# First raw Bass version of the two-layer GNN with residual norms: on-chip counting sort by node block, edge-softmax layers, norm pass and hyperbolic aggregation

A Trainium2 kernel in raw Bass, reviewed for correctness before it was run.

## The reference

~~~python
import numpy as np
import jax
import jax.numpy as jnp
def _softmax(x, axis=-1):
    return jax.nn.softmax(x, axis=axis)
def _gelu(x):
    return jax.nn.gelu(x, approximate=True)
def _silu(x):
    return jax.nn.silu(x)
def _sigmoid(x):
    return jax.nn.sigmoid(x)
def _layernorm(x, axis=-1, eps=1e-05):
    m = jnp.mean(x, axis=axis, keepdims=True)
    v = jnp.var(x, axis=axis, keepdims=True)
    return (x - m) / jnp.sqrt(v + eps)
def _scatter_add(tgt, idx, src, axis=0):
    return tgt.at[idx].add(src)
def _segment_sum(src, seg, n):
    return jax.ops.segment_sum(src, seg, n)
kernel_name = 'mk_gnn_resnorm_d2_gnn_r32_43eabe'
def setup_inputs(seed: int=0):
    np.random.seed(seed)
    _w = jnp.asarray
    def _rec_inputs():
        import jax
        import jax.numpy as jnp
        _gk = jax.random.key(seed)
        x = -0.000202 + 1 * jax.random.normal(jax.random.fold_in(_gk, 1), (50000, 128), jnp.float32)
        src = jax.random.randint(jax.random.fold_in(_gk, 2), (50000,), 0, 50000, jnp.int32)
        dst = jax.random.randint(jax.random.fold_in(_gk, 3), (50000,), 0, 50000, jnp.int32)
        _o = jnp.argsort(dst, stable=True)
        src = src[_o]
        dst = dst[_o]
        edge_attr_128 = -4.21973e-05 + 0.999841 * jax.random.normal(jax.random.fold_in(_gk, 12), (50000, 128), jnp.float32)
        edge_weight = jax.random.uniform(jax.random.fold_in(_gk, 13), (50000,), jnp.float32, 0.0, 0.0624999)
        return (x, src, dst, edge_attr_128, edge_weight)
    x, src, dst, edge_attr_128, edge_weight = _rec_inputs()
    def _L0_gnn_setup():
        import jax, jax.numpy as jnp
        import numpy as np
        N_NODES = 50000
        N_EDGES = 18750
        D = 128
        NEG_SLOPE = (1.0 / 8.0 + 1.0 / 3.0) / 2.0
        def _layer(h, efeat, src, dst, W1, b1, W2, b2, W3, b3):
            m = (h[src] + efeat) @ W1 + b1
            score = jnp.sum(h[dst] * m, axis=-1)
            smax = jax.ops.segment_max(score, dst, num_segments=N_NODES)
            smax = jnp.where(jnp.isfinite(smax), smax, 0.0)
            w = jnp.exp(score - smax[dst])
            denom = jax.ops.segment_sum(w, dst, num_segments=N_NODES)
            wsum = jax.ops.segment_sum(w[:, None] * m, dst, num_segments=N_NODES)
            neigh = wsum / jnp.maximum(denom, 1e-30)[:, None]
            deg = jax.ops.segment_sum(jnp.ones_like(score), dst, num_segments=N_NODES)
            self_msg = h @ W2 + b2
            iso_msg = h @ W3 + b3
            self_msg = jnp.where((deg == 0)[:, None], iso_msg, self_msg)
            x = self_msg + neigh
            return jnp.where(x >= 0, x, x * NEG_SLOPE)
        key = jax.random.key(seed)
        ks = jax.random.split(key, 16)
        inp = {'node_feats': jax.random.normal(ks[0], (N_NODES, D), dtype=jnp.float32), 'edge_feats': jax.random.normal(ks[1], (N_EDGES, D), dtype=jnp.float32), 'src': jax.random.randint(ks[2], (N_EDGES,), 0, N_NODES, dtype=jnp.int32), 'dst': jax.random.randint(ks[3], (N_EDGES,), 0, N_NODES, dtype=jnp.int32)}
        scale = 1.0 / np.sqrt(D)
        i = 4
        for l in range(2):
            for w in (1, 2, 3):
                inp[f'W{w}_l{l}'] = jax.random.uniform(ks[i], (D, D), jnp.float32, -scale, scale)
                i += 1
                inp[f'b{w}_l{l}'] = jnp.zeros((D,), jnp.float32)
        return inp
    _L0_gnn_all = _L0_gnn_setup()
    _L0_gnn_in = {k: v for k, v in _L0_gnn_all.items() if k in ('W1_l0', 'b1_l0', 'W2_l0', 'b2_l0', 'W3_l0', 'b3_l0', 'W1_l1', 'b1_l1', 'W2_l1', 'b2_l1', 'W3_l1', 'b3_l1')}
    del _L0_gnn_all
    def _L1_gnn_setup():
        import jax, jax.numpy as jnp
        import numpy as np
        N = 50000
        D = 128
        E = 25000
        C = 1.0
        MIN_NORM = 1e-15
        PROJ_EPS = 0.004
        def _artanh(y):
            return jnp.arctanh(jnp.clip(y, -1.0 + 1e-07, 1.0 - 1e-07))
        key = jax.random.key(seed)
        k1, k2, k3, k4 = jax.random.split(key, 4)
        x = 0.05 * jax.random.normal(k1, (N, D), dtype=jnp.float32)
        edge_row = jax.random.randint(k2, (E,), 0, N, dtype=jnp.int32)
        edge_col = jax.random.randint(k3, (E,), 0, N, dtype=jnp.int32)
        edge_w = jax.random.uniform(k4, (E,), dtype=jnp.float32) / 16.0
        return {'x': x, 'edge_w': edge_w, 'edge_row': edge_row, 'edge_col': edge_col}
    _L1_gnn_all = _L1_gnn_setup()
    _L1_gnn_in = {k: v for k, v in _L1_gnn_all.items() if k in ()}
    del _L1_gnn_all
    return {'x': x, 'src': src, 'dst': dst, 'edge_attr_128': edge_attr_128, 'edge_weight': edge_weight, 'L0_gnn_W1_l0': _L0_gnn_in['W1_l0'], 'L0_gnn_b1_l0': _L0_gnn_in['b1_l0'], 'L0_gnn_W2_l0': _L0_gnn_in['W2_l0'], 'L0_gnn_b2_l0': _L0_gnn_in['b2_l0'], 'L0_gnn_W3_l0': _L0_gnn_in['W3_l0'], 'L0_gnn_b3_l0': _L0_gnn_in['b3_l0'], 'L0_gnn_W1_l1': _L0_gnn_in['W1_l1'], 'L0_gnn_b1_l1': _L0_gnn_in['b1_l1'], 'L0_gnn_W2_l1': _L0_gnn_in['W2_l1'], 'L0_gnn_b2_l1': _L0_gnn_in['b2_l1'], 'L0_gnn_W3_l1': _L0_gnn_in['W3_l1'], 'L0_gnn_b3_l1': _L0_gnn_in['b3_l1']}
def reference(x, src, dst, edge_attr_128, edge_weight, L0_gnn_W1_l0, L0_gnn_b1_l0, L0_gnn_W2_l0, L0_gnn_b2_l0, L0_gnn_W3_l0, L0_gnn_b3_l0, L0_gnn_W1_l1, L0_gnn_b1_l1, L0_gnn_W2_l1, L0_gnn_b2_l1, L0_gnn_W3_l1, L0_gnn_b3_l1):
    import jax
    import jax.numpy as jnp
    def _L0_gnn_ref(node_feats, edge_feats, src, dst, W1_l0, b1_l0, W2_l0, b2_l0, W3_l0, b3_l0, W1_l1, b1_l1, W2_l1, b2_l1, W3_l1, b3_l1):
        import jax, jax.numpy as jnp
        import numpy as np
        N_NODES = 50000
        N_EDGES = 18750
        D = 128
        NEG_SLOPE = (1.0 / 8.0 + 1.0 / 3.0) / 2.0
        def _layer(h, efeat, src, dst, W1, b1, W2, b2, W3, b3):
            m = (h[src] + efeat) @ W1 + b1
            score = jnp.sum(h[dst] * m, axis=-1)
            smax = jax.ops.segment_max(score, dst, num_segments=N_NODES)
            smax = jnp.where(jnp.isfinite(smax), smax, 0.0)
            w = jnp.exp(score - smax[dst])
            denom = jax.ops.segment_sum(w, dst, num_segments=N_NODES)
            wsum = jax.ops.segment_sum(w[:, None] * m, dst, num_segments=N_NODES)
            neigh = wsum / jnp.maximum(denom, 1e-30)[:, None]
            deg = jax.ops.segment_sum(jnp.ones_like(score), dst, num_segments=N_NODES)
            self_msg = h @ W2 + b2
            iso_msg = h @ W3 + b3
            self_msg = jnp.where((deg == 0)[:, None], iso_msg, self_msg)
            x = self_msg + neigh
            return jnp.where(x >= 0, x, x * NEG_SLOPE)
        h = _layer(node_feats, edge_feats, src, dst, W1_l0, b1_l0, W2_l0, b2_l0, W3_l0, b3_l0)
        h = _layer(h, edge_feats, src, dst, W1_l1, b1_l1, W2_l1, b2_l1, W3_l1, b3_l1)
        return h
    def _L1_gnn_ref(x, edge_w, edge_row, edge_col):
        import jax, jax.numpy as jnp
        import numpy as np
        N = 50000
        D = 128
        E = 25000
        C = 1.0
        MIN_NORM = 1e-15
        PROJ_EPS = 0.004
        def _artanh(y):
            return jnp.arctanh(jnp.clip(y, -1.0 + 1e-07, 1.0 - 1e-07))
        sqrt_c = jnp.float32(np.sqrt(C))
        pn = jnp.maximum(jnp.linalg.norm(x, axis=-1, keepdims=True), MIN_NORM)
        x_tangent = _artanh(sqrt_c * pn) / (sqrt_c * pn) * x
        msgs = edge_w[:, None] * x_tangent[edge_col]
        support_t = jax.ops.segment_sum(msgs, edge_row, num_segments=N)
        un = jnp.maximum(jnp.linalg.norm(support_t, axis=-1, keepdims=True), MIN_NORM)
        y = jnp.tanh(sqrt_c * un) / (sqrt_c * un) * support_t
        yn = jnp.maximum(jnp.linalg.norm(y, axis=-1, keepdims=True), MIN_NORM)
        maxnorm = (1.0 - PROJ_EPS) / sqrt_c
        return jnp.where(yn > maxnorm, y / yn * maxnorm, y)
    x = _layernorm(x + _L0_gnn_ref(x, edge_attr_128, src, dst, L0_gnn_W1_l0, L0_gnn_b1_l0, L0_gnn_W2_l0, L0_gnn_b2_l0, L0_gnn_W3_l0, L0_gnn_b3_l0, L0_gnn_W1_l1, L0_gnn_b1_l1, L0_gnn_W2_l1, L0_gnn_b2_l1, L0_gnn_W3_l1, L0_gnn_b3_l1), axis=-1)
    x = _layernorm(x + _L1_gnn_ref(x, edge_weight, src, dst), axis=-1)
    return x
_drawn_inputs = setup_inputs
def setup_inputs(seed=0):
    import zlib
    import numpy as np
    out = dict(_drawn_inputs(seed))
    spreads = {'L0_gnn_b1_l0': (0.0, 0.1),
     'L0_gnn_b2_l0': (0.0, 0.1),
     'L0_gnn_b3_l0': (0.0, 0.322),
     'L0_gnn_b1_l1': (0.0, 0.1),
     'L0_gnn_b2_l1': (0.0, 0.1),
     'L0_gnn_b3_l1': (0.0, 0.1)}
    factors = {'edge_weight': 4.764}
    for name, (base, spread) in spreads.items():
        noise = np.random.default_rng([zlib.crc32(name.encode()), seed]).standard_normal(out[name].shape)
        drawn = base * np.exp(spread * noise) if base else spread * noise
        out[name] = jnp.asarray(drawn.astype(out[name].dtype))
    for name, factor in factors.items():
        out[name] = (out[name] * factor).astype(out[name].dtype)
    return out
~~~

## The kernel

A first version; none has passed the check yet.

The kernel groups the edges by 128-node block with a counting sort built from one-hot matmuls. It does this once by `dst` for the two attention layers and once by `src` for the hyperbolic aggregation, and scatters compact records to DRAM. Each stage then walks a list of at most 781 (block, record tile) items, keeping a running softmax or a running sum per node while the block stays the same. Norms use only Vector-engine arithmetic: a bit-trick reciprocal square root with four Newton steps, with polynomials for small arguments of artanh and tanh. Within each stage, ordering is by explicit semaphores with register-valued waits inside per-engine loops.

~~~python
import numpy as np
from contextlib import ExitStack
import concourse.bass as bass
from concourse import mybir
F32, BF16, I32 = mybir.dt.float32, mybir.dt.bfloat16, mybir.dt.int32
ALU = mybir.AluOpType
ACT = mybir.ActivationFunctionType
AX = mybir.AxisListType
P = 128
N = 50000
E = 50000
NB = -(-N // P)
NPAD = NB * P
KC = 392
EPAD = P * KC
TAIL = E - (P - 1) * KC
ITEMS = NB + NB - 1
IC = -(-ITEMS // P)
FILL_KEY = float(NPAD)
SLOPE = (1.0 / 8.0 + 1.0 / 3.0) / 2.0
EPS = 1e-5
MASKED = -1.0e30
M_NONE = -1.0e29
XW = 132
class Chain:
    def __init__(self, eng, sem, per_turn=0, turn=None):
        self.eng, self.sem, self.per_turn, self.turn, self.n = eng, sem, per_turn, turn, 0
    def __call__(self, ins, alone=False):
        self.n += 1
        ins.then_inc(self.sem, 1)
        if alone:
            self.eng.wait_ge(self.sem, 1)
        self.eng.wait_ge(self.sem, self.n if self.turn is None else self.turn * self.per_turn + self.n)
    def end(self):
        assert self.turn is None or self.n == self.per_turn, (self.n, self.per_turn)
def rsqrt_steps(nc, link, out, v, t1, t2):
    vi, oi = v.bitcast(I32), out.bitcast(I32)
    link(nc.vector.tensor_scalar(oi, vi, 1, None, ALU.arith_shift_right))
    link(nc.vector.tensor_scalar(oi, oi, -1, 0x5F3759DF, ALU.mult, ALU.add))
    for _ in range(4):
        link(nc.vector.tensor_tensor(t1, out, out, ALU.mult))
        link(nc.vector.tensor_tensor(t2, t1, v, ALU.mult))
        link(nc.vector.tensor_scalar(t1, t2, -0.5, 1.5, ALU.mult, ALU.add))
        link(nc.vector.tensor_tensor(out, out, t1, ALU.mult))
def even_poly_steps(nc, link, out, x2, coefficients, t1):
    link(nc.vector.tensor_scalar(out, x2, coefficients[-1], coefficients[-2], ALU.mult, ALU.add))
    for c in coefficients[-3::-1]:
        link(nc.vector.tensor_tensor(t1, out, x2, ALU.mult))
        link(nc.vector.tensor_scalar(out, t1, c, None, ALU.add))
ARTANH_C = [1.0 / (2 * k + 1) for k in range(6)]
TANH_C = [1.0, -1 / 3, 2 / 15, -17 / 315, 62 / 2835, -1382 / 155925]
def build(nc, x, src, dst, ea, ew, W1a, b1a, W2a, b2a, W3a, b3a, W1b, b1b, W2b, b2b, W3b, b3b, out):
    dram = lambda name, shape, dt: nc.dram_tensor(name, shape, dt, kind="Internal").ap()
    xpad = dram("xpad", [NPAD, P], F32)
    h1 = dram("h1", [NPAD, P], F32)
    h2 = dram("h2", [NPAD, P], F32)
    xtab = dram("xtab", [NPAD, XW], F32)
    outpad = dram("outpad", [NPAD, P], F32)
    sorted_recs = {"dst": dram("dst_sorted", [EPAD, 4], F32), "src": dram("src_sorted", [EPAD, 4], F32)}
    item_tab = {"dst": dram("dst_items", [P * IC, 2], I32), "src": dram("src_items", [P * IC, 2], I32)}
    lay = [(W1a, b1a, W2a, b2a, W3a, b3a), (W1b, b1b, W2b, b2b, W3b, b3b)]
    ctx = ExitStack()
    with ctx:
        sb = lambda name, shape, dt: ctx.enter_context(nc.sbuf_tensor(name, shape, dt))
        pb = lambda name, shape, dt: ctx.enter_context(nc.psum_tensor(name, shape, dt))
        sem = lambda name: ctx.enter_context(nc.semaphore(name))
        ident = sb("ident", [P, P], F32)
        identb = sb("identb", [P, P], BF16)
        iota_n = sb("iota_n", [P, P], F32)
        iota_b = sb("iota_b", [P, KC], F32)
        below = sb("below", [P, P], BF16)
        notbelow = sb("notbelow", [P, P], BF16)
        onesb = sb("onesb", [P, P], BF16)
        zrow = sb("zrow", [NPAD - N, P], F32)
        s_const = sem("s_const")
        s_const0 = sem("s_const0")
        s_cp = sem("s_cp")
        with nc.Block() as block:
            @block.gpsimd
            def _(pool):
                pool.memset(ident[:, :], 0.0).then_inc(s_const0, 1)
                pool.memset(identb[:, :], 0.0).then_inc(s_const0, 1)
                pool.memset(onesb[:, :], 1.0).then_inc(s_const0, 1)
                pool.memset(zrow[:, :], 0.0).then_inc(s_const0, 1)
                pool.iota(iota_n[:, :], pattern=[[1, P]], base=0, channel_multiplier=0,
                          allow_small_or_imprecise_dtypes=True).then_inc(s_const, 1)
                pool.iota(iota_b[:, :], pattern=[[1, KC]], base=0, channel_multiplier=0,
                          allow_small_or_imprecise_dtypes=True).then_inc(s_const, 1)
                pool.wait_ge(s_const0, 4)
                for m in (ident, identb):
                    pool.affine_select(out=m[:, :], in_=m[:, :], compare_op=ALU.not_equal, fill=1.0,
                                       base=0, pattern=[[-1, P]], channel_multiplier=1).then_inc(s_const, 1)
                pool.affine_select(out=below[:, :], in_=onesb[:, :], compare_op=ALU.is_gt, fill=0.0,
                                   base=0, pattern=[[1, P]], channel_multiplier=-1).then_inc(s_const, 1)
                pool.affine_select(out=notbelow[:, :], in_=onesb[:, :], compare_op=ALU.is_ge, fill=0.0,
                                   base=0, pattern=[[-1, P]], channel_multiplier=1).then_inc(s_const, 1)
                pool.wait_ge(s_const, 6)
            @block.sync
            def _(sp):
                sp.dma_start(xpad[0:N, :], x).then_inc(s_cp, 16)
                sp.wait_ge(s_const0, 4)
                sp.dma_start(xpad[N:NPAD, :], zrow[:, :]).then_inc(s_cp, 16)
                sp.wait_ge(s_cp, 32)
        tables = {}
        for kind, key_in, oth_in in (("dst", dst, src), ("src", src, dst)):
            tables[kind] = counting_sort(nc, ctx, kind, key_in, oth_in, ew, sorted_recs[kind], item_tab[kind],
                                         iota_b, below, notbelow, onesb)
        for l, (hin, hout) in enumerate(((xpad, h1), (h1, h2))):
            layer(nc, l, hin, hout, ea, sorted_recs["dst"], item_tab["dst"], tables["dst"], lay[l],
                  ident, identb, iota_n)
        norm_pass(nc, xpad, h2, xtab)
        last_stage(nc, xtab, outpad, sorted_recs["src"], item_tab["src"], tables["src"], iota_n)
        s_final = sem("s_final")
        with nc.Block() as block:
            @block.sync
            def _(sp):
                sp.dma_start(out, outpad[0:N, :]).then_inc(s_final, 16)
                sp.wait_ge(s_final, 16)
def counting_sort(nc, outer, kind, key_in, oth_in, ew, recs_out, items_out, iota_b, below, notbelow, onesb):
    keep = outer.enter_context(nc.sbuf_tensor(f"{kind}_keep", [P, P * IC], F32))
    base = outer.enter_context(nc.sbuf_tensor(f"{kind}_base", [P, P * IC], F32))
    ctx = ExitStack()
    with ctx:
        sb = lambda name, shape, dt: ctx.enter_context(nc.sbuf_tensor(f"{kind}_{name}", shape, dt))
        pb = lambda name, shape, dt: ctx.enter_context(nc.psum_tensor(f"{kind}_{name}", shape, dt))
        sem = lambda name: ctx.enter_context(nc.semaphore(f"{kind}_{name}"))
        ints = sb("ints", [P, 2, KC], I32)
        blk_i = sb("blk_i", [P, KC], I32)
        blk = sb("blk", [P, KC], F32)
        rank = sb("rank", [P, KC], F32)
        third = sb("third", [P, KC], F32)
        recs = sb("recs", [P, KC, 4], F32)
        oh = sb("oh", [P, 4, KC], BF16)
        scr = sb("scr", [P, KC], F32)
        counts = sb("counts", [P, KC], F32)
        off = sb("off", [P, KC], F32)
        ones = sb("ones", [P, KC], F32)
        offsel = sb("offsel", [P, 4], F32)
        pos = sb("pos", [P, 4], I32)
        rec4 = sb("rec4", [P, 4, 4], F32)
        tile_i = sb("tile_i", [P, KC], I32)
        last_item = sb("last_item", [P, KC], F32)
        item_id = sb("item_id", [P, IC], F32)
        item_blk = sb("item_blk", [P, IC], F32)
        item_rows = sb("item_rows", [P, IC, 2], I32)
        item_f = sb("item_f", [P, IC, 2], F32)
        rows_bc = sb("rows_bc", [P, P * IC, 2], I32)
        bank = [pb(f"bank{i}", [P, 512], F32) for i in range(2)]
        s_load, s_fill, s_iota, s_dve = sem("load"), sem("fill"), sem("iota"), sem("dve")
        s_keys, s_oh, s_cnt, s_rank, s_total = sem("keys"), sem("oh"), sem("cnt"), sem("rank"), sem("total")
        s_pos, s_rec, s_off = sem("pos"), sem("rec"), sem("off")
        s_sc = [sem(f"sc{i}") for i in range(4)]
        s_items, s_itab, s_bc = sem("items"), sem("itab"), sem("bc")
        with nc.Block() as block:
            @block.gpsimd
            def _(pool):
                pool.memset(ints[:, 0, :], NPAD).then_inc(s_fill, 1)
                pool.memset(ints[:, 1, :], 0).then_inc(s_fill, 1)
                if kind == "src":
                    pool.memset(third[:, :], 0.0).then_inc(s_fill, 1)
                else:
                    pool.iota(third[:, :], pattern=[[1, KC]], base=0, channel_multiplier=KC,
                              allow_small_or_imprecise_dtypes=True).then_inc(s_fill, 1)
                pool.iota(item_id[:, :], pattern=[[1, IC]], base=0, channel_multiplier=IC,
                          allow_small_or_imprecise_dtypes=True).then_inc(s_iota, 1)
                def turn(c):
                    for j in range(4):
                        pool.wait_ge(s_pos, 1)
                        pool.wait_ge(s_pos, c + j + 1)
                        pool.wait_ge(s_rec, c + j + 1)
                        pool.indirect_dma_start(
                            out=recs_out, out_offset=bass.IndirectOffsetOnAxis(ap=pos[:, j:j + 1], axis=0),
                            in_=rec4[:, j, :], in_offset=None, bounds_check=last_row, oob_is_err=False,
                        ).then_inc(s_sc[j], 16)
                last_row = pool.to_reg(EPAD - 1)
                with pool.Fori(0, KC // 4) as q:
                    turn(q * 4)
                for j in range(4):
                    pool.wait_ge(s_sc[j], 16 * KC // 4)
            @block.sync
            def _(sp):
                sp.wait_ge(s_fill, 3)
                for n, a in enumerate((key_in, oth_in)):
                    sp.dma_start(ints[0:P - 1, n, :], a[0:(P - 1) * KC].rearrange("(p c) -> p c", c=KC)).then_inc(s_load, 16)
                    sp.dma_start(ints[P - 1:P, n, 0:TAIL], a[(P - 1) * KC:E].rearrange("(p c) -> p c", c=TAIL)).then_inc(s_load, 16)
                if kind == "src":
                    sp.dma_start(third[0:P - 1, :], ew[0:(P - 1) * KC].rearrange("(p c) -> p c", c=KC)).then_inc(s_load, 16)
                    sp.dma_start(third[P - 1:P, 0:TAIL], ew[(P - 1) * KC:E].rearrange("(p c) -> p c", c=TAIL)).then_inc(s_load, 16)
                sp.wait_ge(s_items, 1)
                sp.dma_start(items_out.rearrange("(p c) t -> p c t", c=IC), item_rows[:, :, :]).then_inc(s_itab, 16)
                sp.wait_ge(s_itab, 16)
                sp.dma_start(rows_bc[:, :, :],
                             items_out.rearrange("(o c) t -> o c t", o=1).to_broadcast([P, P * IC, 2])).then_inc(s_bc, 16)
            @block.vector
            def _(dve):
                link = Chain(dve, s_dve)
                dve.wait_ge(s_load, 96 if kind == "src" else 64)
                link(nc.vector.tensor_scalar(blk_i[:, :], ints[:, 0, :], 7, None, ALU.arith_shift_right))
                link(nc.vector.tensor_copy(blk[:, :], blk_i[:, :]))
                link(nc.vector.memset(recs[:, :, :], 0.0))
                link(nc.vector.tensor_copy(recs[:, :, 0], ints[:, 0, :]))
                link(nc.vector.tensor_copy(recs[:, :, 1], ints[:, 1, :]))
                link(nc.vector.tensor_copy(recs[:, :, 2], third[:, :]))
                if kind == "dst":
                    link(nc.vector.tensor_scalar(rank[:, :], third[:, :], float(E), None, ALU.is_lt))
                    link(nc.vector.tensor_tensor(recs[:, :, 2], third[:, :], rank[:, :], ALU.mult))
                nc.vector.memset(ones[:, :], 1.0).then_inc(s_keys, 1)
                def onehot(c, j):
                    nc.vector.tensor_scalar(oh[:, j, :], iota_b[:, :], blk[:, bass.ds(c, 1)], None,
                                            ALU.is_equal).then_inc(s_oh, 1)
                def take_rank(c, j):
                    dve.wait_ge(s_cnt, c + 1)
                    nc.vector.scalar_tensor_tensor(scr[:, :], iota_b[:, :], blk[:, bass.ds(c, 1)],
                                                   bank[j % 2][:, 0:KC], ALU.is_equal, ALU.mult,
                                                   accum_out=rank[:, bass.ds(c, 1)]).then_inc(s_rank, 1)
                nc.vector.memset(oh[:, :, :], 0.0).then_inc(s_rank, 2)
                dve.wait_ge(s_keys, 1)
                dve.wait_ge(s_rank, 2)
                with dve.Fori(0, KC // 4) as q:
                    c = q * 4
                    for j in range(4):
                        onehot(c + j, j)
                        take_rank(c + j, j)
                dve.wait_ge(s_total, 1)
                link(nc.vector.tensor_copy(counts[:, :], bank[1][:, 0:KC]))
                link(nc.vector.tensor_tensor_scan(off[:, :], ones[:, :], counts[:, :], 0.0, ALU.mult, ALU.add))
                link(nc.vector.tensor_copy(tile_i[:, :], off[:, :]))
                link(nc.vector.tensor_scalar(tile_i[:, :], tile_i[:, :], 7, None, ALU.arith_shift_right))
                link(nc.vector.tensor_tensor(last_item[:, :], tile_i[:, :], iota_b[:, :], ALU.add))
                link(nc.vector.tensor_tensor(off[:, :], off[:, :], counts[:, :], ALU.subtract))
                dve.wait_ge(s_iota, 1)
                for j in range(IC):
                    link(nc.vector.tensor_scalar(scr[:, 0:NB], last_item[:, 0:NB], item_id[:, j:j + 1], None,
                                                 ALU.is_lt, ALU.add, accum_out=item_blk[:, j:j + 1]))
                link(nc.vector.tensor_scalar(item_f[:, :, 0], item_blk[:, :], float(P), None, ALU.mult))
                link(nc.vector.tensor_tensor(item_f[:, :, 1], item_id[:, :], item_blk[:, :], ALU.subtract))
                link(nc.vector.tensor_scalar(item_f[:, :, 1], item_f[:, :, 1], float(P), None, ALU.mult))
                nc.vector.tensor_copy(item_rows[:, :, :], item_f[:, :, :]).then_inc(s_items, 1)
                with dve.Fori(0, KC // 4) as q:
                    c = q * 4
                    for j in range(4):
                        nc.vector.scalar_tensor_tensor(scr[:, :], iota_b[:, :], blk[:, bass.ds(c + j, 1)],
                                                       off[:, :], ALU.is_equal, ALU.mult,
                                                       accum_out=offsel[:, j:j + 1]).then_inc(s_off, 1)
                        dve.wait_ge(s_off, c + j + 1)
                        nc.vector.tensor_tensor(pos[:, j:j + 1], offsel[:, j:j + 1], rank[:, bass.ds(c + j, 1)],
                                                ALU.add).then_inc(s_pos, 1)
                        nc.vector.tensor_copy(rec4[:, j, :], recs[:, bass.ds(c + j, 1), :].rearrange("p a b -> p (a b)")).then_inc(s_rec, 1)
                    for j in range(4):
                        dve.wait_ge(s_sc[j], q * 16 + 16)
                dve.wait_ge(s_bc, 16)
                link(nc.vector.tensor_copy(base[:, :], rows_bc[:, :, 0]))
                link(nc.vector.memset(keep[:, 0:1], 0.0))
                link(nc.vector.tensor_tensor(keep[:, 1:], base[:, 1:], base[:, :P * IC - 1], ALU.is_equal))
            @block.tensor
            def _(pe):
                mm = lambda c, w, j, **k: nc.tensor.matmul(bank[c][:, 0:KC], w[:, :], oh[:, j, :], skip_group_check=True, **k)
                pe.wait_ge(s_rank, 2)
                mm(0, onesb, 2, start=True, stop=True)
                mm(1, onesb, 3, start=True, stop=True)
                with pe.Fori(0, KC // 4) as q:
                    c = q * 4
                    for j in range(4):
                        pe.wait_ge(s_oh, c + j + 1)
                        pe.wait_ge(s_rank, c + j + 1)
                        mm(j % 2, notbelow, (j - 2) % 4, start=False, stop=True)
                        mm(j % 2, onesb, (j - 1) % 4, start=False, stop=True)
                        mm(j % 2, below, j, start=False, stop=True).then_inc(s_cnt, 1)
                pe.wait_ge(s_rank, KC + 2)
                mm(1, notbelow, 3, start=False, stop=True).then_inc(s_total, 1)
    return keep, base
def layer(nc, l, hin, hout, ea, recs, items, tables, weights, ident, identb, iota_n):
    keep, base = tables
    W1, b1, W2, b2, W3, b3 = weights
    ctx = ExitStack()
    with ctx:
        sb = lambda name, shape, dt: ctx.enter_context(nc.sbuf_tensor(f"l{l}_{name}", shape, dt))
        pb = lambda name, shape, dt: ctx.enter_context(nc.psum_tensor(f"l{l}_{name}", shape, dt))
        sem = lambda name: ctx.enter_context(nc.semaphore(f"l{l}_{name}"))
        w1 = sb("w1", [P, P], F32)
        w1t = sb("w1t", [P, P], F32)
        w23 = sb("w23", [P, 2, P], F32)
        w2 = sb("w2", [P, P], F32)
        b1col = sb("b1col", [P, 1], F32)
        b1bc = sb("b1bc", [P, P], F32)
        brow = sb("brow", [P, 3, P], F32)
        b23 = sb("b23", [P, 2, P], F32)
        rec = sb("rec", [P, 4], F32)
        idx = sb("idx", [P, 2], I32)
        hb = sb("hb", [P, P], F32)
        hs = sb("hs", [P, P], F32)
        ev = sb("ev", [P, P], F32)
        g = sb("g", [P, P], F32)
        loc = sb("loc", [P, 1], F32)
        pen = sb("pen", [P, P], BF16)
        hT = sb("hT", [P, P], F32)
        qT = sb("qT", [P, P], F32)
        gT = sb("gT", [P, P], F32)
        w = sb("w", [P, P], F32)
        wT = sb("wT", [P, P], F32)
        acc = sb("acc", [P, P], F32)
        accn = sb("accn", [P, P], F32)
        accT = sb("accT", [P, P], F32)
        A = sb("A", [P, 2, P], F32)
        pre = sb("pre", [P, P], F32)
        o = sb("o", [P, P], F32)
        st = sb("st", [P, 16], F32)
        col = {n: st[:, k:k + 1] for k, n in enumerate(
            ("M", "L", "Mold", "mx", "Mn", "nMn", "alpha", "Lnew", "ka", "inv", "has", "t"))}
        pT, pQ, pA, pS, pW, pG, pN = [pb(f"p{k}", [P, 512], F32) for k in range(7)]
        names = ("wload", "wdve", "wT", "prep", "rec", "h", "idx", "hs", "ev", "g", "pen", "hT", "hTs", "q", "qs",
                 "a", "gT", "gTs", "s", "m", "al", "w", "wTp", "wTs", "G", "accn", "aT", "aTs", "N", "out", "st", "dve")
        s = {n: sem(n) for n in names}
        K = 14
        with nc.Block() as block:
            @block.sync
            def _(sp):
                sp.dma_start(w1[:, :], W1).then_inc(s["wload"], 16)
                sp.dma_start(w2[:, :], W2).then_inc(s["wload"], 16)
                sp.dma_start(w23[:, 0, :], W3).then_inc(s["wload"], 16)
                for n, b in enumerate((b1, b2, b3)):
                    sp.dma_start(brow[:, n, :], b.rearrange("(o n) -> o n", o=1).to_broadcast([P, P])).then_inc(s["wload"], 16)
                sp.dma_start(b1col[:, :], b1.rearrange("(n o) -> n o", o=1)).then_inc(s["wload"], 16)
                with sp.Fori(0, ITEMS) as i:
                    row = sp.value_load(items[bass.ds(i, 1), 0:1], min_val=0, max_val=NPAD - P)
                    erow = sp.value_load(items[bass.ds(i, 1), 1:2], min_val=0, max_val=EPAD - P)
                    sp.dma_start(rec[:, :], recs[bass.ds(erow, P), :]).then_inc(s["rec"], 16)
                    sp.dma_start(hb[:, :], hin[bass.ds(row, P), :]).then_inc(s["h"], 16)
                    sp.wait_ge(s["out"], i + 1)
                    sp.dma_start(hout[bass.ds(row, P), :], o[:, :]).then_inc(s["st"], 16)
                    sp.wait_ge(s["rec"], 16)
                    sp.wait_ge(s["st"], i * 16 + 16)
            @block.gpsimd
            def _(pool):
                last_row = pool.to_reg(N - 1)
                with pool.Fori(0, ITEMS) as i:
                    pool.wait_ge(s["idx"], 1)
                    pool.wait_ge(s["idx"], i + 1)
                    pool.indirect_dma_start(out=hs[:, :], out_offset=None, in_=hin,
                                            in_offset=bass.IndirectOffsetOnAxis(ap=idx[:, 0:1], axis=0),
                                            bounds_check=last_row, oob_is_err=False).then_inc(s["hs"], 16)
                    pool.indirect_dma_start(out=ev[:, :], out_offset=None, in_=ea,
                                            in_offset=bass.IndirectOffsetOnAxis(ap=idx[:, 1:2], axis=0),
                                            bounds_check=last_row, oob_is_err=False).then_inc(s["ev"], 16)
            @block.vector
            def _(dve):
                dve.wait_ge(s["wload"], 7 * 16)
                link = Chain(dve, s["wdve"])
                link(nc.vector.tensor_tensor(w23[:, 1, :], w2[:, :], w23[:, 0, :], ALU.subtract))
                link(nc.vector.tensor_copy(b23[:, 0, :], brow[:, 2, :]))
                link(nc.vector.tensor_tensor(b23[:, 1, :], brow[:, 0, :], brow[:, 1, :], ALU.add))
                link(nc.vector.tensor_tensor(b23[:, 1, :], b23[:, 1, :], brow[:, 2, :], ALU.subtract))
                link(nc.vector.memset(b1bc[:, :], 0.0))
                link(nc.vector.tensor_scalar(b1bc[:, :], b1bc[:, :], b1col[:, 0:1], None, ALU.add))
                link(nc.vector.memset(st[:, :], 0.0))
                link(nc.vector.memset(acc[:, :], 0.0))
                dve.wait_ge(s["wT"], 1)
                nc.vector.tensor_copy(w1t[:, :], pT[:, 0:P]).then_inc(s["prep"], 1)
                dve.wait_ge(s["prep"], 1)
                with dve.Fori(0, ITEMS) as i:
                    link = Chain(dve, s["dve"], K, i)
                    here = lambda t: t[:, bass.ds(i, 1)]
                    dve.wait_ge(s["rec"], i * 16 + 16)
                    nc.vector.tensor_copy(idx[:, :], rec[:, 1:3]).then_inc(s["idx"], 1)
                    link(nc.vector.tensor_tensor(loc[:, :], rec[:, 0:1], here(base), ALU.subtract))
                    nc.vector.tensor_scalar(pen[:, :], iota_n[:, :], loc[:, 0:1], MASKED, ALU.not_equal, ALU.mult).then_inc(s["pen"], 1)
                    dve.wait_ge(s["hs"], i * 16 + 16)
                    dve.wait_ge(s["ev"], i * 16 + 16)
                    nc.vector.tensor_tensor(g[:, :], hs[:, :], ev[:, :], ALU.add).then_inc(s["g"], 1)
                    link(nc.vector.tensor_tensor(col["Mold"], col["M"], here(keep), ALU.mult))
                    link(nc.vector.tensor_scalar(col["t"], here(keep), -1.0, -M_NONE, ALU.add, ALU.mult))
                    link(nc.vector.tensor_tensor(col["Mold"], col["Mold"], col["t"], ALU.add))
                    dve.wait_ge(s["s"], i + 1)
                    link(nc.vector.reduce_max(col["mx"], pS[:, 0:P], AX.X))
                    link(nc.vector.tensor_tensor(col["Mn"], col["mx"], col["Mold"], ALU.max))
                    nc.vector.tensor_scalar(col["nMn"], col["Mn"], -1.0, None, ALU.mult).then_inc(s["m"], 1)
                    dve.wait_ge(s["al"], i + 1)
                    link(nc.vector.tensor_tensor(col["ka"], col["alpha"], here(keep), ALU.mult))
                    dve.wait_ge(s["w"], i + 1)
                    link(nc.vector.scalar_tensor_tensor(col["L"], col["L"], col["ka"], col["Lnew"], ALU.mult, ALU.add))
                    link(nc.vector.tensor_copy(col["M"], col["Mn"]))
                    dve.wait_ge(s["G"], i + 1)
                    link(nc.vector.scalar_tensor_tensor(acc[:, :], acc[:, :], col["ka"], pG[:, 0:P], ALU.mult, ALU.add))
                    link(nc.vector.tensor_scalar(col["t"], col["L"], 1e-30, None, ALU.max))
                    link(nc.vector.reciprocal(col["inv"], col["t"]))
                    link(nc.vector.tensor_scalar(col["has"], col["L"], 0.0, None, ALU.is_gt))
                    nc.vector.tensor_scalar(accn[:, :], acc[:, :], col["inv"], None, ALU.mult).then_inc(s["accn"], 1)
                    dve.wait_ge(s["a"], i + 1)
                    link(nc.vector.tensor_tensor(A[:, :, :], pA[:, 0:2 * P].rearrange("p (a b) -> p a b", a=2), b23[:, :, :], ALU.add))
                    dve.wait_ge(s["accn"], i + 1)
                    nc.vector.scalar_tensor_tensor(pre[:, :], A[:, 1, :], col["has"], A[:, 0, :], ALU.mult, ALU.add).then_inc(s["wdve"], 1)
                    dve.wait_ge(s["wdve"], i * 2 + 8 + 1)
                    dve.wait_ge(s["N"], i + 1)
                    nc.vector.tensor_tensor(accn[:, :], pre[:, :], pN[:, 0:P], ALU.add).then_inc(s["wdve"], 1)
                    dve.wait_ge(s["wdve"], i * 2 + 8 + 2)
                    nc.vector.scalar_tensor_tensor(o[:, :], accn[:, :], SLOPE, accn[:, :], ALU.mult, ALU.max).then_inc(s["out"], 1)
                    link.end()
            @block.scalar
            def _(act):
                with act.Fori(0, ITEMS) as i:
                    act.wait_ge(s["hT"], i + 1)
                    nc.scalar.copy(hT[:, :], pT[:, 0:P]).then_inc(s["hTs"], 1)
                    act.wait_ge(s["q"], i + 1)
                    nc.scalar.copy(qT[:, :], pQ[:, 0:P]).then_inc(s["qs"], 1)
                    act.wait_ge(s["gT"], i + 1)
                    nc.scalar.copy(gT[:, :], pT[:, P:2 * P]).then_inc(s["gTs"], 1)
                    act.wait_ge(s["m"], i + 1)
                    nc.scalar.activation(col["alpha"], col["Mold"], ACT.Exp, bias=col["nMn"]).then_inc(s["al"], 1)
                    nc.scalar.activation(w[:, :], pS[:, 0:P], ACT.Exp, bias=col["nMn"], accum_out=col["Lnew"]).then_inc(s["w"], 1)
                    act.wait_ge(s["wTp"], i + 1)
                    nc.scalar.copy(wT[:, :], pW[:, 0:P]).then_inc(s["wTs"], 1)
                    act.wait_ge(s["aT"], i + 1)
                    nc.scalar.copy(accT[:, :], pW[:, P:2 * P]).then_inc(s["aTs"], 1)
            @block.tensor
            def _(pe):
                pe.wait_ge(s["wload"], 7 * 16)
                nc.tensor.transpose(pT[:, 0:P], w1[:, :], ident[:, :]).then_inc(s["wT"], 1)
                pe.wait_ge(s["prep"], 1)
                with pe.Fori(0, ITEMS) as i:
                    pe.wait_ge(s["h"], i * 16 + 16)
                    nc.tensor.transpose(pT[:, 0:P], hb[:, :], ident[:, :]).then_inc(s["hT"], 1)
                    pe.wait_ge(s["hTs"], i + 1)
                    nc.tensor.matmul(pQ[:, 0:P], w1t[:, :], hT[:, :], start=True, stop=True).then_inc(s["q"], 1)
                    nc.tensor.matmul(pA[:, 0:2 * P], hT[:, :], w23[:, :, :].rearrange("p a b -> p (a b)"), start=True, stop=True).then_inc(s["a"], 1)
                    pe.wait_ge(s["g"], i + 1)
                    nc.tensor.transpose(pT[:, P:2 * P], g[:, :], ident[:, :]).then_inc(s["gT"], 1)
                    pe.wait_ge(s["qs"], i + 1)
                    pe.wait_ge(s["gTs"], i + 1)
                    pe.wait_ge(s["pen"], i + 1)
                    nc.tensor.matmul(pS[:, 0:P], qT[:, :], gT[:, :], start=True, stop=False)
                    nc.tensor.matmul(pS[:, 0:P], hT[:, :], b1bc[:, :], start=False, stop=False)
                    nc.tensor.matmul(pS[:, 0:P], pen[:, :], identb[:, :], start=False, stop=True).then_inc(s["s"], 1)
                    pe.wait_ge(s["w"], i + 1)
                    nc.tensor.transpose(pW[:, 0:P], w[:, :], ident[:, :]).then_inc(s["wTp"], 1)
                    pe.wait_ge(s["wTs"], i + 1)
                    nc.tensor.matmul(pG[:, 0:P], wT[:, :], g[:, :], start=True, stop=True).then_inc(s["G"], 1)
                    pe.wait_ge(s["accn"], i + 1)
                    nc.tensor.transpose(pW[:, P:2 * P], accn[:, :], ident[:, :]).then_inc(s["aT"], 1)
                    pe.wait_ge(s["aTs"], i + 1)
                    nc.tensor.matmul(pN[:, 0:P], accT[:, :], w1[:, :], start=True, stop=True).then_inc(s["N"], 1)
def normalise_steps(nc, link, out, z, st6, mv, v, r, t1, t2):
    link(nc.vector.bn_stats(st6, z), alone=True)
    link(nc.vector.bn_aggr(mv, st6))
    link(nc.vector.tensor_scalar(v, mv[:, 1:2], EPS, None, ALU.add))
    rsqrt_steps(nc, link, r, v, t1, t2)
    link(nc.vector.tensor_scalar(out, z, mv[:, 0:1], r, ALU.subtract, ALU.mult))
def norm_steps(nc, link, z, scratch, ss, n, r, t1, t2):
    link(nc.vector.tensor_tensor_reduce(out=scratch, in0=z, in1=z, scale=1.0, scalar=0.0,
                                        op0=ALU.mult, op1=ALU.add, accum_out=ss))
    rsqrt_steps(nc, link, r, ss, t1, t2)
    link(nc.vector.tensor_tensor(n, ss, r, ALU.mult))
    link(nc.vector.tensor_scalar(n, n, 1e-15, None, ALU.max))
    link(nc.vector.reciprocal(r, n))
def norm_pass(nc, xpad, h2, xtab):
    ctx = ExitStack()
    with ctx:
        sb = lambda name, shape, dt: ctx.enter_context(nc.sbuf_tensor(f"n_{name}", shape, dt))
        sem = lambda name: ctx.enter_context(nc.semaphore(f"n_{name}"))
        xb, hb, scr = sb("xb", [P, P], F32), sb("hb", [P, P], F32), sb("scr", [P, P], F32)
        row = sb("row", [P, XW], F32)
        st6 = sb("st6", [P, 6], F32)
        c = sb("c", [P, 16], F32)
        at = lambda k: c[:, k:k + 1]
        s_in, s_dve, s_cl, s_ln, s_out, s_st = sem("in"), sem("dve"), sem("cl"), sem("ln"), sem("out"), sem("st")
        s_in2 = sem("in2")
        K = 1 + 3 + 18 + 1 + 22 + 1 + 1 + 4
        with nc.Block() as block:
            @block.sync
            def _(sp):
                with sp.Fori(0, NB) as b:
                    sp.dma_start(xb[:, :], xpad[bass.ds(b * P, P), :]).then_inc(s_in, 16)
                    sp.dma_start(hb[:, :], h2[bass.ds(b * P, P), :]).then_inc(s_in2, 16)
                    sp.wait_ge(s_out, b + 1)
                    sp.dma_start(xtab[bass.ds(b * P, P), :], row[:, :]).then_inc(s_st, 16)
                    sp.wait_ge(s_in, 16)
                    sp.wait_ge(s_st, b * 16 + 16)
            @block.vector
            def _(dve):
                nc.vector.memset(row[:, :], 0.0).then_inc(s_dve, 1)
                dve.wait_ge(s_dve, 1)
                with dve.Fori(0, NB) as b:
                    link = OffsetChain(dve, s_dve, NORM_K, b, 1)
                    dve.wait_ge(s_in, b * 16 + 16)
                    dve.wait_ge(s_in2, b * 16 + 16)
                    link(nc.vector.tensor_tensor(xb[:, :], xb[:, :], hb[:, :], ALU.add))
                    normalise_steps(nc, link, row[:, 0:P], xb[:, :], st6[:, :], c[:, 0:2], at(2), at(3), at(4), at(5))
                    norm_steps(nc, link, row[:, 0:P], scr[:, :], at(6), at(7), at(3), at(4), at(5))
                    nc.vector.tensor_scalar(at(8), at(7), 1.0 - 1e-7, None, ALU.min).then_inc(s_cl, 1)
                    dve.wait_ge(s_cl, b + 1)
                    link(nc.vector.tensor_scalar(at(9), at(8), 0.25, None, ALU.min))
                    link(nc.vector.tensor_tensor(at(9), at(9), at(9), ALU.mult))
                    even_poly_steps(nc, link, at(10), at(9), ARTANH_C, at(4))
                    dve.wait_ge(s_ln, 2 * b + 2)
                    link(nc.vector.tensor_tensor(at(11), at(12), at(13), ALU.subtract))
                    link(nc.vector.tensor_scalar(at(11), at(11), at(3), 0.5, ALU.mult, ALU.mult))
                    link(nc.vector.tensor_tensor(at(10), at(10), at(11), ALU.subtract))
                    link(nc.vector.tensor_scalar(at(4), at(8), 0.25, None, ALU.is_lt))
                    nc.vector.scalar_tensor_tensor(row[:, P:P + 1], at(10), at(4), at(11), ALU.mult, ALU.add).then_inc(s_out, 1)
                    link.end()
            @block.scalar
            def _(act):
                with act.Fori(0, NB) as b:
                    act.wait_ge(s_cl, b + 1)
                    nc.scalar.activation(at(12), at(8), ACT.Ln, bias=1.0, scale=1.0).then_inc(s_ln, 1)
                    nc.scalar.activation(at(13), at(8), ACT.Ln, bias=1.0, scale=-1.0).then_inc(s_ln, 1)
RS_K = 2 + 4 * 4
NORMALISE_K = 3 + RS_K + 1
NORMLEN_K = 1 + RS_K + 3
POLY_K = 1 + 2 * 4
NORM_K = 1 + NORMALISE_K + NORMLEN_K + 2 + POLY_K + 4
class OffsetChain(Chain):
    def __init__(self, eng, sem, per_turn, turn, ahead):
        super().__init__(eng, sem, per_turn, turn)
        self.ahead = ahead
    def __call__(self, ins, alone=False):
        self.n += 1
        ins.then_inc(self.sem, 1)
        if alone:
            self.eng.wait_ge(self.sem, 1)
        self.eng.wait_ge(self.sem, self.turn * self.per_turn + (self.n + self.ahead))
def last_stage(nc, xtab, outpad, recs, items, tables, iota_n):
    keep, base = tables
    ctx = ExitStack()
    with ctx:
        sb = lambda name, shape, dt: ctx.enter_context(nc.sbuf_tensor(f"f_{name}", shape, dt))
        pb = lambda name, shape, dt: ctx.enter_context(nc.psum_tensor(f"f_{name}", shape, dt))
        sem = lambda name: ctx.enter_context(nc.semaphore(f"f_{name}"))
        rec, idx = sb("rec", [P, 4], F32), sb("idx", [P, 1], I32)
        xb, xg = sb("xb", [P, XW], F32), sb("xg", [P, XW], F32)
        wf, loc, A = sb("wf", [P, 1], F32), sb("loc", [P, 1], F32), sb("A", [P, P], F32)
        acc, scr, z, o = (sb(n, [P, P], F32) for n in ("acc", "scr", "z", "o"))
        st6 = sb("st6", [P, 6], F32)
        c = sb("c", [P, 20], F32)
        at = lambda k: c[:, k:k + 1]
        pG = pb("pG", [P, 512], F32)
        s = {n: sem(n) for n in ("rec", "x", "idx", "xg", "A", "G", "dve", "u", "e", "out", "st")}
        K = 2 + 1 + NORMLEN_K + 2 + POLY_K + 5 + 8 + 1 + NORMALISE_K
        with nc.Block() as block:
            @block.sync
            def _(sp):
                with sp.Fori(0, ITEMS) as i:
                    row = sp.value_load(items[bass.ds(i, 1), 0:1], min_val=0, max_val=NPAD - P)
                    erow = sp.value_load(items[bass.ds(i, 1), 1:2], min_val=0, max_val=EPAD - P)
                    sp.dma_start(rec[:, :], recs[bass.ds(erow, P), :]).then_inc(s["rec"], 16)
                    sp.dma_start(xb[:, :], xtab[bass.ds(row, P), :]).then_inc(s["x"], 16)
                    sp.wait_ge(s["out"], i + 1)
                    sp.dma_start(outpad[bass.ds(row, P), :], o[:, :]).then_inc(s["st"], 16)
                    sp.wait_ge(s["rec"], 16)
                    sp.wait_ge(s["st"], i * 16 + 16)
            @block.gpsimd
            def _(pool):
                last_row = pool.to_reg(N - 1)
                with pool.Fori(0, ITEMS) as i:
                    pool.wait_ge(s["idx"], 1)
                    pool.wait_ge(s["idx"], i + 1)
                    pool.indirect_dma_start(out=xg[:, :], out_offset=None, in_=xtab,
                                            in_offset=bass.IndirectOffsetOnAxis(ap=idx[:, 0:1], axis=0),
                                            bounds_check=last_row, oob_is_err=False).then_inc(s["xg"], 16)
            @block.scalar
            def _(act):
                with act.Fori(0, ITEMS) as i:
                    act.wait_ge(s["u"], i + 1)
                    nc.scalar.activation(at(8), at(7), ACT.Exp, scale=-2.0).then_inc(s["e"], 1)
            @block.tensor
            def _(pe):
                with pe.Fori(0, ITEMS) as i:
                    pe.wait_ge(s["A"], i + 1)
                    nc.tensor.matmul(pG[:, 0:P], A[:, :], xg[:, 0:P], start=True, stop=True).then_inc(s["G"], 1)
            @block.vector
            def _(dve):
                nc.vector.memset(acc[:, :], 0.0).then_inc(s["dve"], 1)
                dve.wait_ge(s["dve"], 1)
                with dve.Fori(0, ITEMS) as i:
                    link = OffsetChain(dve, s["dve"], K, i, 1)
                    here = lambda t: t[:, bass.ds(i, 1)]
                    dve.wait_ge(s["rec"], i * 16 + 16)
                    nc.vector.tensor_copy(idx[:, :], rec[:, 1:2]).then_inc(s["idx"], 1)
                    link(nc.vector.tensor_tensor(loc[:, :], rec[:, 0:1], here(base), ALU.subtract))
                    dve.wait_ge(s["xg"], i * 16 + 16)
                    link(nc.vector.tensor_tensor(wf[:, :], rec[:, 2:3], xg[:, P:P + 1], ALU.mult))
                    nc.vector.tensor_scalar(A[:, :], iota_n[:, :], loc[:, 0:1], wf[:, 0:1], ALU.is_equal, ALU.mult).then_inc(s["A"], 1)
                    dve.wait_ge(s["G"], i + 1)
                    link(nc.vector.scalar_tensor_tensor(acc[:, :], acc[:, :], here(keep), pG[:, 0:P], ALU.mult, ALU.add))
                    norm_steps(nc, link, acc[:, :], scr[:, :], at(6), at(16), at(3), at(4), at(5))
                    nc.vector.tensor_copy(at(7), at(16)).then_inc(s["u"], 1)
                    link(nc.vector.tensor_scalar(at(9), at(16), 0.3, None, ALU.min))
                    link(nc.vector.tensor_tensor(at(9), at(9), at(9), ALU.mult))
                    even_poly_steps(nc, link, at(10), at(9), TANH_C, at(4))
                    dve.wait_ge(s["e"], i + 1)
                    link(nc.vector.tensor_scalar(at(11), at(8), 1.0, None, ALU.add))
                    link(nc.vector.reciprocal(at(12), at(11)))
                    link(nc.vector.tensor_scalar(at(11), at(8), -1.0, 1.0, ALU.mult, ALU.add))
                    link(nc.vector.tensor_scalar(at(11), at(11), at(12), at(3), ALU.mult, ALU.mult))
                    link(nc.vector.tensor_tensor(at(10), at(10), at(11), ALU.subtract))
                    link(nc.vector.tensor_scalar(at(4), at(16), 0.3, None, ALU.is_lt))
                    link(nc.vector.scalar_tensor_tensor(at(13), at(10), at(4), at(11), ALU.mult, ALU.add))
                    link(nc.vector.tensor_tensor(at(14), at(13), at(16), ALU.mult))
                    link(nc.vector.tensor_scalar(at(14), at(14), 1e-15, None, ALU.max))
                    link(nc.vector.tensor_scalar(at(4), at(14), 0.996, None, ALU.is_gt))
                    link(nc.vector.reciprocal(at(15), at(14)))
                    link(nc.vector.tensor_scalar(at(15), at(15), 0.996, -1.0, ALU.mult, ALU.add))
                    link(nc.vector.tensor_scalar(at(15), at(15), at(4), None, ALU.mult))
                    link(nc.vector.tensor_scalar(at(15), at(15), 1.0, at(13), ALU.add, ALU.mult))
                    dve.wait_ge(s["x"], i * 16 + 16)
                    link(nc.vector.scalar_tensor_tensor(z[:, :], acc[:, :], at(15), xb[:, 0:P], ALU.mult, ALU.add))
                    link(nc.vector.bn_stats(st6[:, :], z[:, :]), alone=True)
                    link(nc.vector.bn_aggr(c[:, 0:2], st6[:, :]))
                    link(nc.vector.tensor_scalar(at(2), at(1), EPS, None, ALU.add))
                    rsqrt_steps(nc, link, at(3), at(2), at(4), at(5))
                    nc.vector.tensor_scalar(o[:, :], z[:, :], at(0), at(3), ALU.subtract, ALU.mult).then_inc(s["out"], 1)
                    link.end()
_INS = ['x', 'src', 'dst', 'edge_attr_128', 'edge_weight'] + [f'L0_gnn_{p}{k}_l{l}' for l in (0, 1) for k in (1, 2, 3) for p in ('W', 'b')]
def kernel(**inputs):
    import numpy as _np
    import concourse.bacc as _bacc
    from concourse import mybir as _mybir
    from concourse.bass_utils import run_bass_kernel_spmd as _run
    nc = _bacc.Bacc("TRN2", target_bir_lowering=False, num_devices=1)
    arrays, args = {}, []
    for name in _INS:
        a = _np.ascontiguousarray(inputs[name])
        arrays[f"in_{name}_dram"] = a
        args.append(nc.dram_tensor(f"in_{name}_dram", a.shape, _mybir.dt.from_np(a.dtype), kind="ExternalInput").ap())
    args.append(nc.dram_tensor("out_0_dram", (N, P), F32, kind="ExternalOutput").ap())
    build(nc, *args)
    r = _run(nc, [arrays], core_ids=[0])
    return r.results[0]["out_0_dram"]
~~~

## The check

The check is the build for the chip, then a run in the instruction-level simulator with its race detector on. The run must end, and the outputs must be finite and agree with the reference within bounds. The ways it can end:

A. it passes
B. a data race: two accesses to the same memory (SBUF, PSUM or DRAM) that nothing orders, a PSUM bank conflict among them
C. a semaphore race: a wait that different increments can meet, or an increment or clear that is not ordered with a wait and can change what the wait sees
D. deadlock or hang: instructions wait on each other for ever, whether the build finds the cycle, the simulator stops, or the run times out
E. NaN or inf turns up in an output or on the way
F. wrong values: finite, but they differ from the reference by more than the check allows
G. a read of memory that was never written or still holds another tile's data, or an access out of bounds
H. the build refuses the kernel: no space, an operand or instruction that the hardware rules do not allow, or a check of the builder such as low-precision accumulation
I. the chip stops the program with an error

## The review, before the run

**Item table.** `NB`=391, `IC`=7, `ITEMS`=781. `last_item[390]` = (50000>>7)+390 = 780, so items 0..780 cover every block. The largest `row` and `erow` are both 49920, inside the `value_load` limits. Items 781..895 are never loaded.

**Counting sort.** A bank holds all columns before c plus `below` of column c. The three matmuls bring it from c-2 to c, and the closing `notbelow` gives totals.
- One-hot slots: `onehot(c)` follows `take_rank(c-1)`, which waited for `s_cnt` ≥ c. PE last read that slot at c-2. Safe.
- Banks: PE at c waits for `s_rank` ≥ c+1, which with the initial 2 means `take_rank(c-2)` is done. Safe.
- `rank` is complete before use through `s_total`.
- `pos`/`rec4` reuse is held by `dve.wait_ge(s_sc[j], q * 16 + 16)`. Positions are unique and fill all 50176 rows.
- Two residual doubts: `scr` is rewritten by consecutive `take_rank` calls, and four scatters into `recs_out` are in flight together. The scattered rows are disjoint, but a detector that uses the whole destination would object.

**Layer.** There are 14 `link` calls against K=14, and the `wdve` offset of 8 matches the eight preparatory links.
- Seven PSUM banks are used. `pT` and `pW` are each shared by two transposes, and `hTs`, `gTs`, `wTs` and `aTs` separate PE writes from ACT reads. `pS` is read by Vector, then by ACT after `m`.
- `o` is stored, `st` is waited on, and only then is the next `rec` issued, which gates Vector. `hs`, `ev`, `idx` and `g` are closed by `hs`/`ev`/`idx`/`G`.
- Following the waits around one trip gives no cycle.
- The algebra is right: `qT.T @ gT` is h·(gW1), and the b1 and W2/W3 selection through `has` is correct. Masks at -1e30 and -1e29 stay finite, and `1e-30` keeps the reciprocal finite.

**Norm pass.** `NORM_K` = 1+22+22+2+9+4 = 60, which matches the code. The variance plus `EPS` is positive and the squared norm is near 128, so `rsqrt_steps` gets positive input. ln(1-y) at 0.99999988 is finite.

**Last stage, counts.** The code makes 72 links and the formula gives 72. `s["dve"]` ends at 781·72+1 = 56233, which is large but consistent with its waits. `A`, `xg`, `xb` and `o` are ordered by `G`, `idx`, `x` and `st`.

**Last stage, numerics: the least trusted place.** `norm_steps(nc, link, acc[:, :], ...)` feeds the squared norm `ss` straight into `rsqrt_steps`, with no epsilon or floor.

With 50000 random edges over 50000 nodes, about 37% of nodes have no edge as `src`. More have none in the first tile. For these rows `acc` is exactly 0 and so `ss` = 0. Then:
- The seed is 0x5F3759DF, about 1.32e19, with either exact or fp32 integer arithmetic.
- Step 1: `t1` = 1.75e38, `t2` = 0, the factor is 1.5, and `out` = 1.98e19.
- Step 2: `out*out` = 3.93e38, above the fp32 limit of 3.40e38, so `t1` is inf. `t2` = inf·0 = NaN.
- `out` stays NaN, and `n = ss * r` is NaN.

The clamp `tensor_scalar(n, n, 1e-15, None, ALU.max)` comes after the damage. If max propagates NaN, `at(13)`, `at(15)`, `z` and the output rows become NaN. If max drops NaN, the rest recovers (ratio 1, `z` = `xb`), but inf and NaN have already been written on the way. The Trainium skill's VectorE page says the engine computes in fp32, so there is no wider range to hide the overflow. The reference avoids this with a maximum on the norm before dividing.

**Build risks.** SBUF is far below capacity. `then_inc(s_rank, 2)` on a memset, `op1` as the reduction in `tensor_scalar(..., accum_out=...)` and register-addressed scalar operands all depend on the builder. They would fail before the last stage.

Chances: A 6%, B 12%, C 4%, D 4%, E 52%, F 4%, G 3%, H 14%, I 1%.
Forecast: E.

## The result

The version produced NaN or inf.

~~~text
NonfiniteError: f_c has 50 nonfinite elements, 39.0625%
~~~

## The repair

A later version passed the same check. Against the failing version:

~~~diff
--- before.py
+++ after.py
@@ -22,15 +22,18 @@
 MASKED = -1.0e30
 M_NONE = -1.0e29
 XW = 132
+def wait(eng, sem, value):
+    eng.wait_ge(sem, value)
+def wait_apart(eng, sem, value):
+    eng.wait_ge(sem, value)
+    eng.nop(nofuse=True)
 class Chain:
     def __init__(self, eng, sem, per_turn=0, turn=None):
         self.eng, self.sem, self.per_turn, self.turn, self.n = eng, sem, per_turn, turn, 0
     def __call__(self, ins, alone=False):
         self.n += 1
         ins.then_inc(self.sem, 1)
-        if alone:
-            self.eng.wait_ge(self.sem, 1)
-        self.eng.wait_ge(self.sem, self.n if self.turn is None else self.turn * self.per_turn + self.n)
+        (wait_apart if alone else wait)(self.eng, self.sem, self.n if self.turn is None else self.turn * self.per_turn + self.n)
     def end(self):
         assert self.turn is None or self.n == self.per_turn, (self.n, self.per_turn)
 def rsqrt_steps(nc, link, out, v, t1, t2):
@@ -38,8 +41,8 @@
     link(nc.vector.tensor_scalar(oi, vi, 1, None, ALU.arith_shift_right))
     link(nc.vector.tensor_scalar(oi, oi, -1, 0x5F3759DF, ALU.mult, ALU.add))
     for _ in range(4):
-        link(nc.vector.tensor_tensor(t1, out, out, ALU.mult))
-        link(nc.vector.tensor_tensor(t2, t1, v, ALU.mult))
+        link(nc.vector.tensor_tensor(t1, out, v, ALU.mult))
+        link(nc.vector.tensor_tensor(t2, t1, out, ALU.mult))
         link(nc.vector.tensor_scalar(t1, t2, -0.5, 1.5, ALU.mult, ALU.add))
         link(nc.vector.tensor_tensor(out, out, t1, ALU.mult))
 def even_poly_steps(nc, link, out, x2, coefficients, t1):
@@ -165,9 +168,8 @@
                           allow_small_or_imprecise_dtypes=True).then_inc(s_iota, 1)
                 def turn(c):
                     for j in range(4):
-                        pool.wait_ge(s_pos, 1)
                         pool.wait_ge(s_pos, c + j + 1)
-                        pool.wait_ge(s_rec, c + j + 1)
+                        wait_apart(pool, s_rec, c + j + 1)
                         pool.indirect_dma_start(
                             out=recs_out, out_offset=bass.IndirectOffsetOnAxis(ap=pos[:, j:j + 1], axis=0),
                             in_=rec4[:, j, :], in_offset=None, bounds_check=last_row, oob_is_err=False,
@@ -328,14 +330,12 @@
                     sp.dma_start(hb[:, :], hin[bass.ds(row, P), :]).then_inc(s["h"], 16)
                     sp.wait_ge(s["out"], i + 1)
                     sp.dma_start(hout[bass.ds(row, P), :], o[:, :]).then_inc(s["st"], 16)
-                    sp.wait_ge(s["rec"], 16)
-                    sp.wait_ge(s["st"], i * 16 + 16)
+                    wait_apart(sp, s["st"], i * 16 + 16)
             @block.gpsimd
             def _(pool):
                 last_row = pool.to_reg(N - 1)
                 with pool.Fori(0, ITEMS) as i:
-                    pool.wait_ge(s["idx"], 1)
-                    pool.wait_ge(s["idx"], i + 1)
+                    wait_apart(pool, s["idx"], i + 1)
                     pool.indirect_dma_start(out=hs[:, :], out_offset=None, in_=hin,
                                             in_offset=bass.IndirectOffsetOnAxis(ap=idx[:, 0:1], axis=0),
                                             bounds_check=last_row, oob_is_err=False).then_inc(s["hs"], 16)
@@ -472,8 +472,7 @@
                     sp.dma_start(hb[:, :], h2[bass.ds(b * P, P), :]).then_inc(s_in2, 16)
                     sp.wait_ge(s_out, b + 1)
                     sp.dma_start(xtab[bass.ds(b * P, P), :], row[:, :]).then_inc(s_st, 16)
-                    sp.wait_ge(s_in, 16)
-                    sp.wait_ge(s_st, b * 16 + 16)
+                    wait_apart(sp, s_st, b * 16 + 16)
             @block.vector
             def _(dve):
                 nc.vector.memset(row[:, :], 0.0).then_inc(s_dve, 1)
@@ -515,9 +514,7 @@
     def __call__(self, ins, alone=False):
         self.n += 1
         ins.then_inc(self.sem, 1)
-        if alone:
-            self.eng.wait_ge(self.sem, 1)
-        self.eng.wait_ge(self.sem, self.turn * self.per_turn + (self.n + self.ahead))
+        (wait_apart if alone else wait)(self.eng, self.sem, self.turn * self.per_turn + (self.n + self.ahead))
 def last_stage(nc, xtab, outpad, recs, items, tables, iota_n):
     keep, base = tables
     ctx = ExitStack()
@@ -545,14 +542,12 @@
                     sp.dma_start(xb[:, :], xtab[bass.ds(row, P), :]).then_inc(s["x"], 16)
                     sp.wait_ge(s["out"], i + 1)
                     sp.dma_start(outpad[bass.ds(row, P), :], o[:, :]).then_inc(s["st"], 16)
-                    sp.wait_ge(s["rec"], 16)
-                    sp.wait_ge(s["st"], i * 16 + 16)
+                    wait_apart(sp, s["st"], i * 16 + 16)
             @block.gpsimd
             def _(pool):
                 last_row = pool.to_reg(N - 1)
                 with pool.Fori(0, ITEMS) as i:
-                    pool.wait_ge(s["idx"], 1)
-                    pool.wait_ge(s["idx"], i + 1)
+                    wait_apart(pool, s["idx"], i + 1)
                     pool.indirect_dma_start(out=xg[:, :], out_offset=None, in_=xtab,
                                             in_offset=bass.IndirectOffsetOnAxis(ap=idx[:, 0:1], axis=0),
                                             bounds_check=last_row, oob_is_err=False).then_inc(s["xg"], 16)
~~~

## Which parts matter

Each of these was run through the same check:

- only the part of the repair at lines 25 to 25 (from `class Chain:`) of the failing version: produced NaN or inf, as before
- the repair without its part at lines 31 to 42 (from `if alone:`) of the failing version: produced NaN or inf, as before
- the repair without its part at lines 168 to 332 (from `pool.wait_ge(s_pos, 1)`) of the failing version: passed the check
- the repair without its part at lines 337 to 338 (from `pool.wait_ge(s["idx"], 1)`) of the failing version: passed the check
- the repair without its part at lines 475 to 520 (from `sp.wait_ge(s_in, 16)`) of the failing version: passed the check
- the repair without its part at lines 548 to 555 (from `sp.wait_ge(s["rec"], 16)`) of the failing version: passed the check

## Why

**The cause** is the order of the products in `rsqrt_steps`, applied to a squared norm that can be exactly zero:

`link(nc.vector.tensor_tensor(t1, out, out, ALU.mult))`
`link(nc.vector.tensor_tensor(t2, t1, v, ALU.mult))`

In `last_stage`, `norm_steps(nc, link, acc[:, :], scr[:, :], at(6), at(16), at(3), at(4), at(5))` puts the squared norm of each `acc` row in `at(6)` and passes it on as `v`. `acc` starts at zero, and a row stays zero while no edge of its node has been added. With 50000 random edges over 50000 nodes, about 37% of the nodes never appear as `src`.

**The arithmetic for v = 0:**
- The shift gives 0, so the seed is the bit pattern 0x5F3759DF, perhaps rounded by fp32 arithmetic, about 1.32e19.
- Newton step 1: `out*out` is about 1.75e38, still finite. Times zero it is 0, the factor is 1.5, and `out` becomes about 1.98e19.
- Newton step 2: `out*out` is about 3.93e38, above the fp32 limit of 3.40e38. `t1` becomes inf, and inf times zero is then NaN.

`t1` is `at(4)`, a [128, 1] column of the tile named `f_c`. The tool reports 50 non-finite elements, and 50/128 is 39.0625%, so the checked operand was one such column. Fifty zero rows fit the expected 47 or so. A column that had simply never been written would have been ending G, a read of memory that was never written, not this message.

**What cures it.** The repair computes `t1 = out * v` and then `t2 = t1 * out`. For v = 0 both are 0, each step multiplies `out` by 1.5, and `out` ends near 6.7e19. Then `n = ss * r` is 0, the clamp lifts it to 1e-15, the reciprocal is 1e15, and the rest of the trip gives `at(13)` = 1, if the Exp of so small an argument returns 1, and `z` = `xb`, since `acc` is 0. For a positive normal `v`, `out*v` stays near the square root of `v`, so nothing large arises. This is a cure of the arithmetic, and the check is not silenced.

**What the runs decide.** The repair without its part at lines 31 to 42 still gave NaN or inf. That part also holds an edit to `Chain.__call__`, and no run separates the two. The code does: no call on a plain `Chain` passes `alone=True`, because both `bn_stats` links go through `OffsetChain`. The edit therefore issues the same waits as before. The two product lines are what is left.

The helpers `wait` and `wait_apart`, tried alone, did not help. Each of the other four parts could be left out singly and the check still passed. They swap an extra constant wait for a `nop` after the real one, and none of them touches the arithmetic that gave this message. The two swapped product lines as the whole repair: not run. Leaving out all four other parts together: not run.

**Not settled.** The message names neither the column, the instruction nor the loop trip. That the first bad value is the inf in `at(4)` follows from the arithmetic. Nor is it shown whether the later `ALU.max` would pass NaN on or replace it. The purpose of the `wait_apart` edits is not shown either.

## On a chip

The overflow would very likely happen on a chip too, since the Trainium skill's VectorE page gives the engine's compute as fp32 and the code supplies zero squared norms. Whether it reaches the output depends on what `tensor_scalar(n, n, 1e-15, None, ALU.max)` does with NaN, which nothing shown states. If NaN passes, the rows of nodes without an outgoing edge come out NaN; if it is dropped, those rows recover.

## The review in hindsight

The review was right in letter and in cause. The step that decided it was asking which rows reach `rsqrt_steps` with `ss` = 0 and running two Newton steps in numbers, up to "`out*out` = 3.93e38, above the fp32 limit of 3.40e38". It did not count the later clamp as a defence, because the bad value is written before it. It had also cleared the norm pass by input range (squared norm near 128, variance plus `EPS`), and the tool's name `f_c` agrees that the last stage fails.

One remark, not an error: it framed the fault as a squared norm fed in "with no epsilon or floor". The repair adds neither. It changes the order of the products inside `rsqrt_steps`, two lines the review worked through but never quoted. The same arithmetic would have shown that `out*v` first stays finite at zero, so the helper itself was another place to point at.

Its doubts about `scr`, the scatters in flight together and the builder's rules did not come true: the version that passed keeps those lines.

## What to carry to other kernels

When a kernel replaces a square root or reciprocal square root with a bit-trick seed and Newton steps, run the steps by hand for an input of exactly zero. The seed is near 1e19, each step multiplies it by 1.5, and the square of the estimate overflows fp32 in the second step. Multiplying by the input first (`out*v`, then `*out`) keeps the intermediates of these four steps finite at zero, though the estimate itself is then only a large number whose later uses need checking, while a clamp after the steps comes too late for this check. Ask which rows can be exactly zero, such as graph nodes with no edges or accumulators not yet filled.
